# A change to a kernel

A Trainium2 kernel in raw Bass. Each change is traced through the code before it is run; then its result is given, and at the end why.

## The inputs

The reference program's inputs, by name, type and shape:

~~~text
L0_attn_X: float32 [2, 1024, 256]
L0_attn_ln_g: float32 [256]
L0_attn_ln_b: float32 [256]
L0_attn_Wq: float32 [256, 256]
L0_attn_bq: float32 [256]
L0_attn_Wk: float32 [256, 256]
L0_attn_bk: float32 [256]
L0_attn_Wv: float32 [256, 256]
L0_attn_bv: float32 [256]
L0_attn_Wo: float32 [256, 256]
L0_attn_bo: float32 [256]
L0_ffn_U: float32 [8, 256, 64]
L0_ffn_V: float32 [8, 64, 256]
L0_ffn_W1: float32 [256, 256]
L0_ffn_b1: float32 [256]
L0_ffn_W2: float32 [256, 8]
L0_ffn_b2: float32 [8]
~~~

## The kernel

This version passes the check below. Parts that the changes do not touch are left out, as marked.

~~~python
from contextlib import ExitStack
import concourse.bass as bass
from concourse import mybir
ALU = mybir.AluOpType
ACT = mybir.ActivationFunctionType
AX = mybir.AxisListType
F32 = mybir.dt.float32
F32R = mybir.dt.float32r
BF16 = mybir.dt.bfloat16
I32 = mybir.dt.int32
P = 128
HEADS = 16
DH = 16
HPG = 4
GROUPS = HEADS // HPG
VW = 32
CHUNK = 512
TPC = CHUNK // P
LN_EPS = 1e-5
MASKED = -1e30
RSQRT_MAGIC = float(0x5F3759DF)
DVE_RING, ACT_RING = 4, 3
PROBS = 3
ROWS = 3 * DH
HALF = P // 2
def max_units(chunk):
    units = []
    for t in range(chunk * TPC, (chunk + 1) * TPC):
        for k0 in range(0, (t + 1) * P, CHUNK):
            w = min(CHUNK, (t + 1) * P - k0)
            n = 2 if w <= 2 * P else 1
            units += [(t, k0, w, m, n, k0 + w == (t + 1) * P) for m in range(0, 2, n)]
    return units
def first_query(c, kt):
    return max(kt * P, c * CHUNK)
def block_of(n, chunks):
    return n // (chunks * GROUPS), n // GROUPS % chunks, n % GROUPS
def paced(items, k0, k1):
    total, at, out = sum(w for w, _ in items), 0, []
    for w, ev in items:
        out.append((k0 + (k1 - k0) * (at + w / 2) / total, ev))
        at += w
    return out
def project(b, c, ks):
    return [(0.4, ("xt", b, c, k)) for k in ks]
def finish(b, c, ks):
    ts = range(c * TPC, (c + 1) * TPC, 2)
    return ([(0.7, ("norm", b, c, k)) for k in ks] + [(1.7, ("r1", b, t)) for t in ts]
            + [(0.7, ("ln", 2, b, c, part)) for part in range(4)] + [(0.5, ("x1t", b, c, k)) for k in ks]
            + [(1.7, ("h", b, c, k)) for k in ks] + [(0.9, ("lg", b, c)), (0.1, ("weigh", b, c)), (0.9, ("alpha", b, c))])
def mixture(b, c):
    ts = range(c * TPC, (c + 1) * TPC)
    out = []
    for t in range(ts[0], ts[-1] + 3):
        out += [(1.7, ("vx", b, t))] * (t in ts) + [(0.5, ("avt", b, t - 1))] * (t - 1 in ts) + [(1.7, ("u", b, t - 2))] * (t - 2 in ts)
    out += [(0.5, ("ln", 3, b, c, 0)), (0.9, ("ln", 3, b, c, 1))]
    for i in range(2):
        out += [(0.5, ("ln", 3, b, c, 2 + i)), (0.0, ("store", b, c, i))]
    return out
def program_order(batches, chunks, parts):
    ks = range(parts)
    blocks = batches * chunks * GROUPS
    units = [max_units(c) for c in range(chunks)]
    todo = [(n, u) for n in range(blocks) for u in range(len(units[block_of(n, chunks)[1]]))]
    track = [(n, kt) for n in range(blocks) for kt in range(TPC * (block_of(n, chunks)[1] + 1))]
    begins = [track.index((n, 0)) for n in range(blocks)]
    last_kt = [TPC * (block_of(n, chunks)[1] + 1) - 1 for n in range(blocks)]
    needed = [sum(1 for m, _ in todo if m <= n) for n in range(blocks)]
    half = begins[chunks * GROUPS]
    qk1 = [(1.7, ("qk", 1, m, c, 1)) for c in range(chunks) for m in ks] + [(1.7, ("qk", 1, m, 0, 0)) for m in ks]
    ln1 = [(1.0, ("ln", 1, 1, c, part)) for c in range(chunks) for part in range(4)]
    side = paced([(1.7, ("v", 0, t)) for t in (4, 6)], 0, 2) + paced(ln1, 0.5, 5)
    side += paced([e for c in range(chunks) for e in project(1, c, ks)], 4, 6) + paced(qk1, 6, 16)
    side += paced([(1.7, ("qk", 1, m, 1, 0)) for m in ks], 17, 20)
    side += [(begins[GROUPS] + 12.0, ("load", 1, 0)), (begins[GROUPS] + 14.0, ("bo", 1, 0))]
    side += paced(finish(0, 0, ks), begins[GROUPS] + 3.5, begins[GROUPS] + 16) + paced(mixture(0, 0), begins[GROUPS] + 16, half + 0.5)
    side += paced([(1.7, ("v", 1, t)) for t in (0, 2, 4, 6)], half + 0.05, half + 5)
    side += paced(finish(0, 1, ks), half + 3.5, half + 13) + paced(mixture(0, 1), half + 13, half + 25)
    side += [(half + 14.0, ("load", 1, 1)), (half + 16.0, ("bo", 1, 1))]
    side += paced(finish(1, 0, ks), half + 25, half + 34) + paced(mixture(1, 0), half + 34, half + 47.5)
    side.sort(key=lambda e: e[0])
    order = [("load", 0, 0), ("weights", 0), ("load", 0, 1)]
    order += [("ln", 1, 0, c, part) for c in range(chunks) for part in range(4)]
# ... lines 84 to 88 left out
    def issue_max(upto):
        nonlocal issued
        while issued < min(upto, len(todo)):
            n, u = todo[issued]
            order.append(("max", n, u))
            issued += 1
            if issued in needed:
                order.append(("split", needed.index(issued)))
                due.append((issued + 2, needed.index(issued)))
            while due and issued >= due[0][0]:
                order.append(("rows", due.pop(0)[1]))
    def rows_upto(n):
        while due and due[0][1] <= n:
            order.append(("rows", due.pop(0)[1]))
    course = [(0, needed[0] + 3)] + [(begins[n] - 3.5, needed[n] + 2) for n in range(2, blocks)] + [(len(track), len(todo))]
    def target(k):
        for (k0, n0), (k1, n1) in zip(course, course[1:]):
            if k < k1:
                return n0 + (n1 - n0) * (k - k0) / (k1 - k0)
        return len(todo)
# ... lines 109 to 113 left out
                issue_max(issued + 1)
        order += [("kload", 0, g, c) for g in range(GROUPS)]
    order.append(("early", 1))
    for k in range(len(track) + 3):
        for m in range(2):
            if k < len(track):
                n, kt = track[k]
# ... lines 121 to 130 left out
            issue_max(int(target(k + (m + 1) / 2)))
            if 2 <= k < len(track) + 2 and m == 0 and track[k - 2][1] == last_kt[track[k - 2][0]]:
                order += [("drain", track[k - 2][0]), ("spread", track[k - 2][0])]
            while side and side[0][0] < k + (m + 1) / 2:
                order.append(side.pop(0)[1])
        if 0 < k <= len(track):
            order.append(("value", *track[k - 1]))
    order += [e for _, e in finish(1, chunks - 1, ks)] + [e for _, e in mixture(1, chunks - 1)]
    return order
def block_kernel(nc, x, vecs, rows, wq, wk, wv, wo, w1, w2, vt, ut, out):
    NB, S, D = x.shape
    T = S // P
    C = S // CHUNK
    KC = D // P
    E = w2.shape[1]
    ER = vt.shape[1]
    RC = ER // P
    G = GROUPS
    units = [max_units(c) for c in range(C)]
    order = program_order(NB, C, KC)
    x_v = x.rearrange("b (t p) d -> b p t d", p=P)
    out_v = out.rearrange("b (t p) d -> b p t d", p=P)
    with ExitStack() as ctx:
        def sb(name, shape, dt=F32):
            return ctx.enter_context(nc.sbuf_tensor(name, shape, dt))
        def sem(name):
            return ctx.enter_context(nc.semaphore(name))
# ... lines 158 to 164 left out
        cols = sb("cols", [P, 5, KC])
        flat = sb("flat", [P, 2 * D + E])
        ident = sb("ident", [P, P])
        ident_b = sb("ident_b", [P, P], BF16)
        mask = sb("mask", [P, P], BF16)
        x_in = sb("x_in", [P, T, D])
        x1 = sb("x1", [P, T, D])
        xt = sb("xt", [P, C, KC, CHUNK])
        qk = sb("qk", [P, 2, 2, C, KC, CHUNK])
        va = sb("va", [P, T, HEADS, DH, 2])
        stq = [sb(f"stq{g}", [P, 2, CHUNK], F32R) for g in range(G)]
        stk = [sb(f"stk{g}", [P, C, 2, CHUNK], F32R) for g in range(G)]
        pr = [sb(f"pr{i}", [P, HPG, CHUNK]) for i in range(PROBS)]
        mx = sb("mx", [P, 2, C, 2, 2, TPC])
        mhl = sb("mhl", [P, 2, 2, 2, 2, TPC], F32R)
        mrow = sb("mrow", [4 * HPG * 2, 2, P], F32R)
        av_raw = sb("av_raw", [P, 2, CHUNK])
        o_t = sb("o_t", [P, KC, 2, CHUNK])
        st6 = sb("st6", [P, 3, TPC, 6])
        mv = sb("mv", [P, 3, TPC, 2])
        nv = sb("nv", [P, 4, TPC])
        rstd = sb("rstd", [P, 3, TPC])
        lg = sb("lg", [P, C, TPC, E])
        le = sb("le", [P, C, TPC, E])
        sm = sb("sm", [P, C, TPC])
        alpha = sb("alpha", [P, C, TPC, E])
# ... lines 191 to 194 left out
        ps = ctx.enter_context(nc.psum_tensor("ps", [P, 8, CHUNK], F32))
# ... lines 196 to 198 left out
        s_w = {n: sem(f"s_w_{n}") for n in ("qk", "v", "o", "1", "2", "vt", "ut")}
# ... lines 200 to 203 left out
        s_stack_init = sem("s_stack_init")
        s_ones = sem("s_ones")
# ... lines 206 to 210 left out
        s_dve_full = sem("s_dve_full")
        s_dve_free = sem("s_dve_free")
        s_high = sem("s_high")
        s_stk = [[sem(f"s_stk{g}_{c}") for c in range(C)] for g in range(G)]
        s_stq = [sem(f"s_stq{g}") for g in range(G)]
        s_split = sem("s_split")
        s_rows = [sem(f"s_rows{i}") for i in range(2)]
        s_causal = sem("s_causal")
        s_value = sem("s_value")
        s_drain = sem("s_drain")
        s_spread = [sem(f"s_spread{i}") for i in range(2)]
        s_norm = sem("s_norm")
        s_x1 = sem("s_x1_done")
        s_logits = sem("s_logits")
        s_weighed = sem("s_weighed")
        s_y = sem("s_y")
        s_out = [sem(f"s_out{c}") for c in range(C)]
        def count(*kinds):
            return {ev: n + 1 for n, ev in enumerate(e for e in order if e[0] in kinds)}
        def count_ln(w):
            return {ev: n + 1 for n, ev in enumerate(e for e in order if e[0] == "ln" and e[1] == w and e[4] >= 2)}
        n_act = count("xt", "score", "x1t", "h", "avt")
        n_dve = count("qk", "v", "max", "rows", "r1", "lg", "vx", "u")
        n_high = count("qk")
        n_ln1, n_ln2, n_ln3 = count_ln(1), count_ln(2), count_ln(3)
        n_weigh, n_logits = count("weigh"), count("lg")
        n_split = count("split")
        n_value, n_norm = count("value"), count("norm")
        LOADS = 16 * 4
        def place(n):
            return block_of(n, C)
        def last_kt(c):
            return TPC * (c + 1) - 1
        def on_diagonal(n, kt):
            return kt >= place(n)[1] * TPC
        n_causal = {ev: n + 1 for n, ev in enumerate(e for e in order if e[0] == "value" and on_diagonal(*e[1:]))}
        dve_at, dve_before = {}, {}
        filled, at = [0] * DVE_RING, 0
        for ev in n_dve:
# ... lines 250 to 255 left out
        def act_bank(ev):
            return ps[:, DVE_RING + (n_act[ev] - 1) % ACT_RING, :]
        def dve_bank(ev):
            return ps[:, dve_at[ev], :]
        def dve_pair(ev):
            return ps[:, dve_at[ev]:dve_at[ev] + 2, :]
        def strip(i, n=ROWS):
            return slice(i * HALF, i * HALF + n)
        def probs(n, kt):
            return pr[(n_value["value", n, kt] - 1) % PROBS]
        def tile(t):
            return slice(t * P, (t + 1) * P)
        def normed(b, t):
            return x1[:, t, :] if b else pr[t // TPC][:, t % TPC // 2, t % 2 * D:(t % 2 + 1) * D]
        block = ctx.enter_context(nc.Block())
        @block.sync
        def _(sp):
            def weight(dst, src, name):
                sp.dma_start(dst, src.rearrange("(k p) n -> p k n", p=P)).then_inc(s_w[name], 16)
            for ev in order:
                kind, b = ev[:2]
# ... lines 277 to 289 left out
                if kind == "early":
                    for c in range(C):
                        sp.dma_start(x1[:, c * TPC:(c + 1) * TPC, :], x_v[b, :, c * TPC:(c + 1) * TPC, :]).then_inc(s_early[c], 16)
                    weight(w_o[:], wo, "o")
                    weight(w_1[:], w1, "1")
# ... lines 295 to 297 left out
                if kind in ("kload", "qload"):
                    _, _, g, c = ev
                    w = 1 if kind == "kload" else 0
                    sp.wait_ge(s_dve_free, n_dve["qk", b, KC - 1, c, w])
                    if kind == "kload" and b == 0 and c == 0:
                        sp.wait_ge(s_stack_init, g + 1)
                    if kind == "kload" and b:
                        sp.wait_ge(s_act_full, n_act["score", ((b - 1) * C + C - 1) * G + g, last_kt(C - 1), 1, 1])
                    if kind == "qload" and b + c:
                        n = (b * C + c - 1) * G + g
                        sp.wait_ge(s_act_full, n_act["score", n, last_kt(place(n)[1]), 1, 1])
                    done = s_stk[g][c] if kind == "kload" else s_stq[g]
                    to = stk[g][:, c] if kind == "kload" else stq[g]
                    for i in range(2):
                        head = slice((2 * g + i) * DH, (2 * g + i + 1) * DH)
                        both, one = strip(i, 2 * DH), slice(i * HALF + 2 * DH, i * HALF + ROWS)
                        if kind == "kload":
                            first, second = qk[head, 1, :, c], qk[head, 1, 0, c]
                        else:
                            high = qk[head, 0, 0, c].rearrange("p m s -> p (m s)").unsqueeze(1)
                            first, second = high.to_broadcast([DH, 2, KC * CHUNK]), qk[head, 0, 1, c]
                        sp.dma_start(to[both].bitcast(F32), first).then_inc(done, 16)
                        sp.dma_start(to[one].bitcast(F32), second).then_inc(done, 16)
                if kind == "rows":
                    n = ev[1]
                    g = place(n)[2]
                    sp.wait_ge(s_dve_free, n_dve[ev])
                    for i in range(2):
                        sp.dma_start(stq[g][i * HALF + ROWS:i * HALF + ROWS + 2].bitcast(F32),
                                     mrow[i * 4 * TPC:(i + 1) * 4 * TPC, n % 2, :].bitcast(F32)).then_inc(s_rows[n % 2], 16)
                if kind == "spread":
                    n = ev[1]
                    b, c, g = place(n)
                    sp.wait_ge(s_drain, n + 1)
                    if b + c:
                        before = divmod(b * C + c - 1, C)
                        sp.wait_ge(s_dve_full, n_dve["r1", before[0], before[1] * TPC + TPC - 2])
                    sp.dma_start(o_t[g % 2 * HALF:(g % 2 + 1) * HALF, g // 2], av_raw[:, n % 2, :]).then_inc(s_spread[n % 2], 16)
                if kind == "store":
                    _, _, c, i = ev
                    t = c * TPC + 2 * i
                    sp.wait_ge(s_y, n_ln3["ln", 3, b, c, 2 + i])
                    sp.dma_start(out_v[b, :, t:t + 2, :], x1[:, t:t + 2, :]).then_inc(s_out[c], 16)
            for c in range(C):
                sp.wait_ge(s_out[c], 16 * 2 * NB)
        @block.gpsimd
        def _(pool):
            pool.memset(ident[:], 0.0).then_inc(s_ident, 1)
            pool.wait_ge(s_ident, 1)
            pool.affine_select(out=ident[:], in_=ident[:], compare_op=ALU.not_equal, fill=1.0, base=0,
                               pattern=[[-1, P]], channel_multiplier=1).then_inc(s_ident, 1)
            for g in range(G):
                pool.memset(stk[g][:].bitcast(F32), -1.0).then_inc(s_stack_init, 1)
            pool.memset(ident_b[:], 0.0).then_inc(s_mask, 1)
            pool.memset(mask[:], 0.0).then_inc(s_mask, 1)
            pool.wait_ge(s_mask, 2)
            pool.affine_select(out=ident_b[:], in_=ident_b[:], compare_op=ALU.not_equal, fill=1.0, base=0,
                               pattern=[[-1, P]], channel_multiplier=1).then_inc(s_mask, 1)
            pool.affine_select(out=mask[:], in_=mask[:], compare_op=ALU.is_ge, fill=MASKED, base=0,
                               pattern=[[-1, P]], channel_multiplier=1).then_inc(s_mask, 1)
            pool.memset(va[:, :, :, :, 1:], 1.0).then_inc(s_ones, 1)
            for ev in order:
                kind, b = ev[:2]
                if kind == "bo":
                    c = ev[2]
                    if b + c == 0:
                        pool.wait_ge(s_flat, 16)
                    if b == 0:
                        pool.wait_ge(s_xh, n_ln1["ln", 1, 0, c, 3])
                    for t in range(c * TPC, (c + 1) * TPC):
                        if t % 2 == 0:
                            pool.wait_ge(s_x[t // 2], 16 * (b + 1))
                        pool.tensor_tensor(x_in[:, t, :], x_in[:, t, :], flat[:, D:2 * D], ALU.add).then_inc(s_bo, 1)
                if kind == "value" and ev in n_causal:
                    _, n, kt = ev
                    q0 = kt * P % CHUNK
                    blk = probs(n, kt)[:, :, q0:q0 + P]
                    pool.wait_ge(s_act_free, n_act["score", n, kt, 1, 1])
                    pool.affine_select(out=blk, in_=blk, compare_op=ALU.is_ge, fill=0.0, base=0,
                                       pattern=[[0, HPG], [1, P]], channel_multiplier=-1).then_inc(s_causal, 1)
        @block.scalar
        def _(act):
            act.wait_ge(s_cols, 16)
            nc.scalar.activation(le[:, 0, 0, 0:1], cols[:, 0, 0:1], ACT.Exp)
            for ev in order:
# ... lines 383 to 394 left out
                if kind == "qk":
                    _, _, m, c, w = ev
                    act.wait_ge(s_dve_full, n_dve[ev])
                    if b and m == 0:
                        for g in range(G):
                            act.wait_ge(s_stk[g][c] if w else s_stq[g], LOADS * (((b - 1) + 1) if w else (b - 1) * C + c + 1))
                    nc.scalar.activation(qk[:, w, 0, c, m].bitcast(F32R), dve_bank(ev),
                                         ACT.Identity, bias=cols[:, 2 + w, m:m + 1]).then_inc(s_high, 1)
                if kind == "score":
                    _, n, kt, m, i = ev
                    at0 = first_query(place(n)[1], kt) % CHUNK
                    if m == i == 0 and n_value["value", n, kt] > PROBS:
                        act.wait_ge(s_value, n_value["value", n, kt] - PROBS)
                    act.wait_ge(s_act_full, n_act[ev])
                    nc.scalar.activation(probs(n, kt)[:, 2 * i + m, at0:], act_bank(ev)[:, at0:],
                                         ACT.Exp, scale=DH ** -0.5).then_inc(s_act_free, 1)
                if kind == "drain":
                    n = ev[1]
                    act.wait_ge(s_value, n_value["value", n, last_kt(place(n)[1])])
                    if n >= 2:
                        act.wait_ge(s_spread[n % 2], 16 * (n // 2))
                    nc.scalar.activation(av_raw[:, n % 2, :], values_bank, ACT.Copy).then_inc(s_drain, 1)
                if kind == "weigh":
                    c = ev[2]
                    act.wait_ge(s_logits, n_logits["lg", b, c])
                    nc.scalar.activation(le[:, c], lg[:, c], ACT.Exp).then_inc(s_weighed, 1)
                if kind == "avt":
                    t = ev[2]
                    act.wait_ge(s_act_full, n_act[ev])
                    if t >= 2:
                        act.wait_ge(s_dve_full, n_dve["u", b, t - 2])
                    nc.scalar.activation(avt[:, t % 2, :], act_bank(ev), ACT.Copy).then_inc(s_act_free, 1)
        @block.vector
        def _(dve):
            done = [0]
            def link(ins):
                done[0] += 1
                ins.then_inc(s_dve, 1)
                dve.wait_ge(s_dve, done[0])
            def statistics(w, ts, src):
                for i, t in ts:
                    ins = nc.vector.bn_stats(st6[:, w, i, :], src(t))
                link(ins)
                for i, t in ts:
                    ins = nc.vector.bn_aggr(mv[:, w, i, :], st6[:, w, i, :])
                link(ins)
            def make_rstd(w):
                v, i, yy, t = (nv[:, n, :] for n in range(4))
                link(nc.vector.tensor_scalar(v, mv[:, w, :, 1], LN_EPS, None, ALU.add))
                link(nc.vector.tensor_scalar(i.bitcast(I32), v.bitcast(I32), 1, None, ALU.logical_shift_right))
                link(nc.vector.tensor_scalar(yy.bitcast(I32), i.bitcast(I32), -1.0, RSQRT_MAGIC, ALU.mult, ALU.add))
                for step in range(3):
                    link(nc.vector.tensor_tensor(t, yy, yy, ALU.mult))
                    link(nc.vector.scalar_tensor_tensor(i, t, -0.5, v, ALU.mult, ALU.mult))
                    dst = rstd[:, w, :] if step == 2 else yy
                    link(nc.vector.scalar_tensor_tensor(dst, i, 1.5, yy, ALU.add, ALU.mult))
            def normalize(w, ts, dst, src, done_):
                for i, t in ts:
                    ins = nc.vector.tensor_scalar(dst(t), src(t), mv[:, w, i, 0:1], rstd[:, w, i:i + 1], ALU.subtract, ALU.mult)
                ins.then_inc(done_, 1)
            def residual(t):
                return x_in[:, t, :]
            def mixed(t):
                return x1[:, t, :]
            for ev in order:
                kind, b = ev[:2]
                if kind == "ln":
# ... lines 462 to 477 left out
                    elif w == 2:
                        if part == 2 and b == 0:
                            dve.wait_ge(s_act_full, n_act["xt", 1, c, KC - 1])
                        if part == 2 and b:
                            dve.wait_ge(s_out[c], 16 * 2 * b)
                        normalize(1, ts, mixed, residual, s_x1)
                    else:
                        normalize(2, ts, mixed, mixed, s_y)
                if kind == "qk":
                    _, _, m, c, w = ev
                    if n_high[ev] == 1:
                        dve.wait_ge(s_cols, 16)
                        dve.wait_ge(s_flat, 16)
                    dve.wait_ge(s_high, n_high[ev])
                    nc.vector.scalar_tensor_tensor(
                        qk[:, w, 1, c, m].bitcast(F32R), dve_bank(ev), cols[:, 2 + w, m:m + 1],
                        qk[:, w, 0, c, m], ALU.add, ALU.subtract).then_inc(s_dve_free, 1)
                if kind == "v":
                    t = ev[2]
                    dve.wait_ge(s_dve_full, n_dve[ev])
                    if b:
                        dve.wait_ge(s_value, n_value["value", b * C * G - 1, last_kt(C - 1)])
                    nc.vector.tensor_tensor(
                        va[:, t:t + 2, :, :, 0],
                        dve_bank(ev).rearrange("p (t h d) -> p t h d", t=2, h=HEADS),
                        flat[:, 0:D].rearrange("p (h d) -> p h d", h=HEADS).unsqueeze(1).to_broadcast([P, 2, HEADS, DH]),
                        ALU.add).then_inc(s_dve_free, 1)
                if kind == "max":
                    _, n, u = ev
# ... lines 507 to 509 left out
                    if u == 0 and n >= 2:
                        dve.wait_ge(s_split, n_split["split", n - 2])
                    dst = mx[:, n % 2, k0 // CHUNK, :, m:m + heads, t % TPC]
                    src = dve_pair(ev)[:, :, 0:heads * w].rearrange("p i (m k) -> p i m k", k=w)
                    nc.vector.tensor_reduce(dst, src, AX.X, ALU.max).then_inc(s_dve_free, 1)
                    newest = n_dve[ev]
                if kind == "split":
                    n = ev[1]
                    dve.wait_ge(s_dve_free, newest)
                    whole = mx[:, n % 2, 0]
                    for part in range(place(n)[1]):
                        link(nc.vector.tensor_tensor(whole, whole, mx[:, n % 2, part + 1], ALU.max))
                    if n >= 2:
                        dve.wait_ge(s_dve_full, n_dve["rows", n - 2])
                    link(nc.vector.tensor_copy(mhl[:, n % 2, :, 0], whole))
                    nc.vector.tensor_tensor(mhl[:, n % 2, :, 1], whole, mhl[:, n % 2, :, 0].bitcast(F32),
                                            ALU.subtract).then_inc(s_split, 1)
                if kind == "rows":
                    n = ev[1]
                    dve.wait_ge(s_dve_full, n_dve[ev])
                    if n >= 2:
                        dve.wait_ge(s_rows[n % 2], 32 * (n // 2))
                    nc.vector.tensor_copy(mrow[:, n % 2, :], dve_bank(ev)[0:4 * HPG * 2, 0:P]).then_inc(s_dve_free, 1)
                if kind == "norm":
                    _, _, c, k = ev
                    for n in range((b * C + c) * G + 2 * k, (b * C + c) * G + 2 * k + 2):
                        dve.wait_ge(s_spread[n % 2], 16 * (n // 2 + 1))
                    link(nc.vector.reciprocal(o_t[:, k, 1, :], o_t[:, k, 1, :]))
                    nc.vector.tensor_tensor(o_t[:, k, 0, :], o_t[:, k, 0, :], o_t[:, k, 1, :], ALU.mult).then_inc(s_norm, 1)
                if kind == "r1":
                    t = ev[2]
                    dve.wait_ge(s_dve_full, n_dve[ev])
                    dve.wait_ge(s_bo, b * T + t + 2)
                    nc.vector.tensor_tensor(x_in[:, t:t + 2, :], dve_bank(ev).rearrange("p (t d) -> p t d", t=2),
                                            x_in[:, t:t + 2, :], ALU.add).then_inc(s_dve_free, 1)
                if kind == "lg":
                    c = ev[2]
                    dve.wait_ge(s_dve_full, n_dve[ev])
                    b2 = flat[:, 2 * D:].unsqueeze(1).to_broadcast([P, TPC, E])
                    nc.vector.tensor_tensor(lg[:, c], dve_bank(ev)[:, 0:TPC * E].rearrange("p (t e) -> p t e", t=TPC), b2,
                                            ALU.add).then_inc(s_dve_free, 1)
                    dve.wait_ge(s_dve_free, n_dve[ev])
                    link(nc.vector.tensor_reduce(sm[:, c], lg[:, c], AX.X, ALU.max))
# ... lines 553 to 576 left out
        def _(pe):
            def take_act(ev):
                if n_act[ev] > ACT_RING:
                    pe.wait_ge(s_act_free, n_act[ev] - ACT_RING)
                return act_bank(ev)
            def take_dve(ev):
                if dve_before[ev]:
                    pe.wait_ge(s_dve_free, dve_before[ev])
                return dve_bank(ev)
            def weights(name, b, n=16):
                if b == 0:
                    pe.wait_ge(s_w[name], n)
            def product(out_, lhs, rhs, n):
                for k in range(n):
                    last = nc.tensor.matmul(out_, lhs(k), rhs(k), start=(k == 0), stop=(k == n - 1))
                return last
            pe.wait_ge(s_ident, 2)
            for ev in order:
# ... lines 595 to 621 left out
                if kind == "max":
# ... lines 623 to 625 left out
                    if u == 0:
                        pe.wait_ge(s_stq[g], LOADS * (b * C + c + 1))
                        for i in range(c + 1):
                            pe.wait_ge(s_stk[g][i], LOADS * (b + 1))
                        if n == 0:
                            pe.wait_ge(s_mask, 4)
                    take_dve(ev)
                    banks = dve_pair(ev)
                    for m in range(heads):
                        for i in range(2):
                            last = nc.tensor.matmul(banks[:, i, m * w:(m + 1) * w], stq[g][strip(i), m0 + m, tile(t % TPC)],
                                                    stk[g][strip(i), k0 // CHUNK, m0 + m, 0:w], start=(m == 0),
                                                    stop=(m == heads - 1 and not diagonal))
                    if diagonal:
                        for i in range(2):
                            last = nc.tensor.matmul(banks[:, i, 0:heads * w].rearrange("p (m k) -> p m k", k=w)[:, :, w - P:],
                                                    ident_b[:], mask[:].unsqueeze(1).to_broadcast([P, heads, P]),
                                                    start=False, stop=True)
                    last.then_inc(s_dve_full, 1)
                if kind == "rows":
                    n = ev[1]
                    pe.wait_ge(s_split, n_split["split", n])
                    nc.tensor.transpose(take_dve(ev)[0:4 * HPG * 2, 0:P],
                                        mhl[:, n % 2].rearrange("p i a m t -> p (i a m t)").bitcast(F32),
                                        ident[:]).then_inc(s_dve_full, 1)
                if kind == "score":
                    _, n, kt, m, i = ev
                    b, c, g = place(n)
                    at0 = first_query(c, kt) % CHUNK
                    if i == 0:
                        if kt == 0 and m == 0:
                            if n == 0:
                                pe.wait_ge(s_stack_init, G)
                            pe.wait_ge(s_rows[n % 2], 32 * (n // 2 + 1))
                        take_act(("score", n, kt, m, 1))
                    bank = take_act(ev)
                    nc.tensor.matmul(bank[:, at0:], stk[g][strip(i, ROWS + 2), kt // TPC, m, tile(kt % TPC)],
                                     stq[g][strip(i, ROWS + 2), m, at0:],
                                     start=True, stop=True).then_inc(s_act_full, 1)
                if kind == "value":
                    _, n, kt = ev
                    b, c, g = place(n)
                    at0 = first_query(c, kt) % CHUNK
                    if ev in n_causal:
                        pe.wait_ge(s_causal, n_causal[ev])
                    else:
                        pe.wait_ge(s_act_free, n_act["score", n, kt, 1, 1])
                    if n_value[ev] == 1:
                        pe.wait_ge(s_ones, 1)
                    if g == 0:
                        pe.wait_ge(s_dve_free, n_dve["v", b, kt // 2 * 2])
# ... lines 677 to 724 left out
def kernel(**inputs):
# ... lines 726 to 730 left out
    D = x.shape[-1]
    n = D // P
    def by_pairs(v):
        return v.reshape(-1, HEADS // HPG, 2, n, DH).transpose(0, 3, 1, 2, 4).reshape(v.shape)
    def by_partition(v):
        return v.reshape(n, P).T
# ... lines 737 to 748 left out
    for name, v in ins.items():
        v = np.ascontiguousarray(v)
        arrays[f"in_{name}"] = v
        args.append(nc.dram_tensor(f"in_{name}", v.shape, mybir.dt.from_np(v.dtype), kind="ExternalInput").ap())
    out = nc.dram_tensor("out_y", x.shape, mybir.dt.from_np(x.dtype), kind="ExternalOutput").ap()
# ... lines 754 to 757 left out
~~~

## The check

Each version is built for the chip and then run in the instruction-level simulator with its race detector on. The run must end, and the outputs must be finite and agree with the reference within bounds. A version can fail by a data race, a semaphore race, a deadlock, NaN or inf, wrong values, a read of memory that it has not written, or a refusal by the build. The simulator fills memory that was never written with NaN and refuses most reads of bytes that still belong to an earlier tile.

## Change 1, to the kernel above

~~~diff
--- before.py
+++ after.py
@@ -5,7 +5,6 @@
 ACT = mybir.ActivationFunctionType
 AX = mybir.AxisListType
 F32 = mybir.dt.float32
-F32R = mybir.dt.float32r
 BF16 = mybir.dt.bfloat16
 I32 = mybir.dt.int32
 P = 128
@@ -21,8 +20,9 @@
 RSQRT_MAGIC = float(0x5F3759DF)
 DVE_RING, ACT_RING = 4, 3
 PROBS = 3
-ROWS = 3 * DH
-HALF = P // 2
+TERMS, PARTS = 6, 3
+ROWS = TERMS * DH
+RES = 3
 def max_units(chunk):
     units = []
     for t in range(chunk * TPC, (chunk + 1) * TPC):
@@ -56,6 +56,20 @@
     out += [(0.5, ("ln", 3, b, c, 0)), (0.9, ("ln", 3, b, c, 1))]
     for i in range(2):
         out += [(0.5, ("ln", 3, b, c, 2 + i)), (0.0, ("store", b, c, i))]
+    return out
+def with_parts(order):
+    out, pending, age = [], None, 0
+    for ev in order:
+        if pending and ev[0] in ("kload", "qload"):
+            out.append(pending)
+            pending = None
+        out.append(ev)
+        age += 1
+        if pending and (ev[0] == "qk" or age > 3):
+            out.append(pending)
+            pending = None
+        if ev[0] == "qk":
+            pending, age = ("part", *ev[1:]), 0
     return out
 def program_order(batches, chunks, parts):
     ks = range(parts)
@@ -147,7 +161,7 @@
     RC = ER // P
     G = GROUPS
     units = [max_units(c) for c in range(C)]
-    order = program_order(NB, C, KC)
+    order = with_parts(program_order(NB, C, KC))
     x_v = x.rearrange("b (t p) d -> b p t d", p=P)
     out_v = out.rearrange("b (t p) d -> b p t d", p=P)
     with ExitStack() as ctx:
@@ -170,14 +184,16 @@
         x_in = sb("x_in", [P, T, D])
         x1 = sb("x1", [P, T, D])
         xt = sb("xt", [P, C, KC, CHUNK])
-        qk = sb("qk", [P, 2, 2, C, KC, CHUNK])
+        qk = sb("qk", [P, 2, C, PARTS, KC, CHUNK], BF16)
+        res = sb("res", [P, RES, CHUNK])
         va = sb("va", [P, T, HEADS, DH, 2])
-        stq = [sb(f"stq{g}", [P, 2, CHUNK], F32R) for g in range(G)]
-        stk = [sb(f"stk{g}", [P, C, 2, CHUNK], F32R) for g in range(G)]
+        stq = [sb(f"stq{g}", [P, HPG, CHUNK], BF16) for g in range(G)]
+        stk = [sb(f"stk{g}", [P, C, HPG, CHUNK], BF16) for g in range(G)]
         pr = [sb(f"pr{i}", [P, HPG, CHUNK]) for i in range(PROBS)]
         mx = sb("mx", [P, 2, C, 2, 2, TPC])
-        mhl = sb("mhl", [P, 2, 2, 2, 2, TPC], F32R)
-        mrow = sb("mrow", [4 * HPG * 2, 2, P], F32R)
+        mres = sb("mres", [P, 2, 2, TPC])
+        mhl = sb("mhl", [P, 2, PARTS, 2, 2, TPC], BF16)
+        mrow = sb("mrow", [PARTS * HPG * TPC, 2, P], BF16)
         av_raw = sb("av_raw", [P, 2, CHUNK])
         o_t = sb("o_t", [P, KC, 2, CHUNK])
         st6 = sb("st6", [P, 3, TPC, 6])
@@ -211,6 +227,8 @@
         s_dve_full = sem("s_dve_full")
         s_dve_free = sem("s_dve_free")
         s_high = sem("s_high")
+        s_mid = sem("s_mid")
+        s_low = sem("s_low")
         s_stk = [[sem(f"s_stk{g}_{c}") for c in range(C)] for g in range(G)]
         s_stq = [sem(f"s_stq{g}") for g in range(G)]
         s_split = sem("s_split")
@@ -231,12 +249,12 @@
             return {ev: n + 1 for n, ev in enumerate(e for e in order if e[0] == "ln" and e[1] == w and e[4] >= 2)}
         n_act = count("xt", "score", "x1t", "h", "avt")
         n_dve = count("qk", "v", "max", "rows", "r1", "lg", "vx", "u")
-        n_high = count("qk")
+        n_high, n_part = count("qk"), count("part")
         n_ln1, n_ln2, n_ln3 = count_ln(1), count_ln(2), count_ln(3)
         n_weigh, n_logits = count("weigh"), count("lg")
         n_split = count("split")
         n_value, n_norm = count("value"), count("norm")
-        LOADS = 16 * 4
+        LOADS = 16 * 6
         def place(n):
             return block_of(n, C)
         def last_kt(c):
@@ -259,8 +277,6 @@
             return ps[:, dve_at[ev], :]
         def dve_pair(ev):
             return ps[:, dve_at[ev]:dve_at[ev] + 2, :]
-        def strip(i, n=ROWS):
-            return slice(i * HALF, i * HALF + n)
         def probs(n, kt):
             return pr[(n_value["value", n, kt] - 1) % PROBS]
         def tile(t):
@@ -298,9 +314,7 @@
                 if kind in ("kload", "qload"):
                     _, _, g, c = ev
                     w = 1 if kind == "kload" else 0
-                    sp.wait_ge(s_dve_free, n_dve["qk", b, KC - 1, c, w])
-                    if kind == "kload" and b == 0 and c == 0:
-                        sp.wait_ge(s_stack_init, g + 1)
+                    sp.wait_ge(s_low, n_part["part", b, KC - 1, c, w])
                     if kind == "kload" and b:
                         sp.wait_ge(s_act_full, n_act["score", ((b - 1) * C + C - 1) * G + g, last_kt(C - 1), 1, 1])
                     if kind == "qload" and b + c:
@@ -310,21 +324,19 @@
                     to = stk[g][:, c] if kind == "kload" else stq[g]
                     for i in range(2):
                         head = slice((2 * g + i) * DH, (2 * g + i + 1) * DH)
-                        both, one = strip(i, 2 * DH), slice(i * HALF + 2 * DH, i * HALF + ROWS)
-                        if kind == "kload":
-                            first, second = qk[head, 1, :, c], qk[head, 1, 0, c]
-                        else:
-                            high = qk[head, 0, 0, c].rearrange("p m s -> p (m s)").unsqueeze(1)
-                            first, second = high.to_broadcast([DH, 2, KC * CHUNK]), qk[head, 0, 1, c]
-                        sp.dma_start(to[both].bitcast(F32), first).then_inc(done, 16)
-                        sp.dma_start(to[one].bitcast(F32), second).then_inc(done, 16)
+                        heads = slice(2 * i, 2 * i + 2)
+                        own = qk[head, w, c].rearrange("p n m s -> p n (m s)")
+                        row = 0
+                        for part_of_q, parts_of_k in ((0, 3), (1, 2), (2, 1)):
+                            rows_ = slice(row, row + parts_of_k * DH)
+                            row = rows_.stop
+                            src = own[:, 0:parts_of_k] if w else own[:, part_of_q:part_of_q + 1].to_broadcast([DH, parts_of_k, KC * CHUNK])
+                            sp.dma_start(to[rows_, heads], src).then_inc(done, 16)
                 if kind == "rows":
                     n = ev[1]
                     g = place(n)[2]
                     sp.wait_ge(s_dve_free, n_dve[ev])
-                    for i in range(2):
-                        sp.dma_start(stq[g][i * HALF + ROWS:i * HALF + ROWS + 2].bitcast(F32),
-                                     mrow[i * 4 * TPC:(i + 1) * 4 * TPC, n % 2, :].bitcast(F32)).then_inc(s_rows[n % 2], 16)
+                    sp.dma_start(stq[g][ROWS:ROWS + PARTS], mrow[:, n % 2, :]).then_inc(s_rows[n % 2], 16)
                 if kind == "spread":
                     n = ev[1]
                     b, c, g = place(n)
@@ -332,7 +344,7 @@
                     if b + c:
                         before = divmod(b * C + c - 1, C)
                         sp.wait_ge(s_dve_full, n_dve["r1", before[0], before[1] * TPC + TPC - 2])
-                    sp.dma_start(o_t[g % 2 * HALF:(g % 2 + 1) * HALF, g // 2], av_raw[:, n % 2, :]).then_inc(s_spread[n % 2], 16)
+                    sp.dma_start(o_t[g % 2 * (P // 2):(g % 2 + 1) * (P // 2), g // 2], av_raw[:, n % 2, :]).then_inc(s_spread[n % 2], 16)
                 if kind == "store":
                     _, _, c, i = ev
                     t = c * TPC + 2 * i
@@ -346,8 +358,6 @@
             pool.wait_ge(s_ident, 1)
             pool.affine_select(out=ident[:], in_=ident[:], compare_op=ALU.not_equal, fill=1.0, base=0,
                                pattern=[[-1, P]], channel_multiplier=1).then_inc(s_ident, 1)
-            for g in range(G):
-                pool.memset(stk[g][:].bitcast(F32), -1.0).then_inc(s_stack_init, 1)
             pool.memset(ident_b[:], 0.0).then_inc(s_mask, 1)
             pool.memset(mask[:], 0.0).then_inc(s_mask, 1)
             pool.wait_ge(s_mask, 2)
@@ -356,6 +366,10 @@
             pool.affine_select(out=mask[:], in_=mask[:], compare_op=ALU.is_ge, fill=MASKED, base=0,
                                pattern=[[-1, P]], channel_multiplier=1).then_inc(s_mask, 1)
             pool.memset(va[:, :, :, :, 1:], 1.0).then_inc(s_ones, 1)
+            pool.wait_ge(s_ones, 1)
+            for g in range(G):
+                pool.memset(stk[g][ROWS:ROWS + PARTS], -1.0).then_inc(s_stack_init, 1)
+                pool.wait_ge(s_stack_init, g + 1)
             for ev in order:
                 kind, b = ev[:2]
                 if kind == "bo":
@@ -368,6 +382,16 @@
                         if t % 2 == 0:
                             pool.wait_ge(s_x[t // 2], 16 * (b + 1))
                         pool.tensor_tensor(x_in[:, t, :], x_in[:, t, :], flat[:, D:2 * D], ALU.add).then_inc(s_bo, 1)
+                if kind == "part":
+                    _, _, m, c, w = ev
+                    pool.wait_ge(s_mid, n_part[ev])
+                    pool.tensor_tensor(qk[:, w, c, 2, m], res[:, n_part[ev] % RES], qk[:, w, c, 1, m],
+                                       ALU.subtract).then_inc(s_low, 1)
+                if kind == "norm":
+                    _, _, c, k = ev
+                    for n in range((b * C + c) * G + 2 * k, (b * C + c) * G + 2 * k + 2):
+                        pool.wait_ge(s_spread[n % 2], 16 * (n // 2 + 1))
+                    pool.tensor_tensor(o_t[:, k, 0, :], o_t[:, k, 0, :], o_t[:, k, 1, :], ALU.divide).then_inc(s_norm, 1)
                 if kind == "value" and ev in n_causal:
                     _, n, kt = ev
                     q0 = kt * P % CHUNK
@@ -398,8 +422,12 @@
                     if b and m == 0:
                         for g in range(G):
                             act.wait_ge(s_stk[g][c] if w else s_stq[g], LOADS * (((b - 1) + 1) if w else (b - 1) * C + c + 1))
-                    nc.scalar.activation(qk[:, w, 0, c, m].bitcast(F32R), dve_bank(ev),
+                    nc.scalar.activation(qk[:, w, c, 0, m], dve_bank(ev),
                                          ACT.Identity, bias=cols[:, 2 + w, m:m + 1]).then_inc(s_high, 1)
+                if kind == "part":
+                    _, _, m, c, w = ev
+                    act.wait_ge(s_dve_free, n_dve["qk", b, m, c, w])
+                    nc.scalar.activation(qk[:, w, c, 1, m], res[:, n_part[ev] % RES], ACT.Copy).then_inc(s_mid, 1)
                 if kind == "score":
                     _, n, kt, m, i = ev
                     at0 = first_query(place(n)[1], kt) % CHUNK
@@ -489,9 +517,11 @@
                         dve.wait_ge(s_cols, 16)
                         dve.wait_ge(s_flat, 16)
                     dve.wait_ge(s_high, n_high[ev])
+                    if n_high[ev] > RES:
+                        dve.wait_ge(s_low, n_high[ev] - RES)
                     nc.vector.scalar_tensor_tensor(
-                        qk[:, w, 1, c, m].bitcast(F32R), dve_bank(ev), cols[:, 2 + w, m:m + 1],
-                        qk[:, w, 0, c, m], ALU.add, ALU.subtract).then_inc(s_dve_free, 1)
+                        res[:, n_high[ev] % RES], dve_bank(ev), cols[:, 2 + w, m:m + 1],
+                        qk[:, w, c, 0, m], ALU.add, ALU.subtract).then_inc(s_dve_free, 1)
                 if kind == "v":
                     t = ev[2]
                     dve.wait_ge(s_dve_full, n_dve[ev])
@@ -521,21 +551,16 @@
                         link(nc.vector.tensor_tensor(whole, whole, mx[:, n % 2, part + 1], ALU.max))
                     if n >= 2:
                         dve.wait_ge(s_dve_full, n_dve["rows", n - 2])
-                    link(nc.vector.tensor_copy(mhl[:, n % 2, :, 0], whole))
-                    nc.vector.tensor_tensor(mhl[:, n % 2, :, 1], whole, mhl[:, n % 2, :, 0].bitcast(F32),
-                                            ALU.subtract).then_inc(s_split, 1)
+                    link(nc.vector.tensor_copy(mhl[:, n % 2, 0], whole))
+                    link(nc.vector.tensor_tensor(mres[:], whole, mhl[:, n % 2, 0], ALU.subtract))
+                    link(nc.vector.tensor_copy(mhl[:, n % 2, 1], mres[:]))
+                    nc.vector.tensor_tensor(mhl[:, n % 2, 2], mres[:], mhl[:, n % 2, 1], ALU.subtract).then_inc(s_split, 1)
                 if kind == "rows":
                     n = ev[1]
                     dve.wait_ge(s_dve_full, n_dve[ev])
                     if n >= 2:
-                        dve.wait_ge(s_rows[n % 2], 32 * (n // 2))
-                    nc.vector.tensor_copy(mrow[:, n % 2, :], dve_bank(ev)[0:4 * HPG * 2, 0:P]).then_inc(s_dve_free, 1)
-                if kind == "norm":
-                    _, _, c, k = ev
-                    for n in range((b * C + c) * G + 2 * k, (b * C + c) * G + 2 * k + 2):
-                        dve.wait_ge(s_spread[n % 2], 16 * (n // 2 + 1))
-                    link(nc.vector.reciprocal(o_t[:, k, 1, :], o_t[:, k, 1, :]))
-                    nc.vector.tensor_tensor(o_t[:, k, 0, :], o_t[:, k, 0, :], o_t[:, k, 1, :], ALU.mult).then_inc(s_norm, 1)
+                        dve.wait_ge(s_rows[n % 2], 16 * (n // 2))
+                    nc.vector.tensor_copy(mrow[:, n % 2, :], dve_bank(ev)[0:PARTS * HPG * TPC, 0:P]).then_inc(s_dve_free, 1)
                 if kind == "r1":
                     t = ev[2]
                     dve.wait_ge(s_dve_full, n_dve[ev])
@@ -633,8 +658,8 @@
                     banks = dve_pair(ev)
                     for m in range(heads):
                         for i in range(2):
-                            last = nc.tensor.matmul(banks[:, i, m * w:(m + 1) * w], stq[g][strip(i), m0 + m, tile(t % TPC)],
-                                                    stk[g][strip(i), k0 // CHUNK, m0 + m, 0:w], start=(m == 0),
+                            last = nc.tensor.matmul(banks[:, i, m * w:(m + 1) * w], stq[g][0:ROWS, 2 * i + m0 + m, tile(t % TPC)],
+                                                    stk[g][0:ROWS, k0 // CHUNK, 2 * i + m0 + m, 0:w], start=(m == 0),
                                                     stop=(m == heads - 1 and not diagonal))
                     if diagonal:
                         for i in range(2):
@@ -645,9 +670,8 @@
                 if kind == "rows":
                     n = ev[1]
                     pe.wait_ge(s_split, n_split["split", n])
-                    nc.tensor.transpose(take_dve(ev)[0:4 * HPG * 2, 0:P],
-                                        mhl[:, n % 2].rearrange("p i a m t -> p (i a m t)").bitcast(F32),
-                                        ident[:]).then_inc(s_dve_full, 1)
+                    nc.tensor.matmul(take_dve(ev)[0:PARTS * HPG * TPC, 0:P], mhl[:, n % 2].rearrange("p a i m t -> p (a i m t)"),
+                                     ident_b[:], start=True, stop=True).then_inc(s_dve_full, 1)
                 if kind == "score":
                     _, n, kt, m, i = ev
                     b, c, g = place(n)
@@ -656,11 +680,11 @@
                         if kt == 0 and m == 0:
                             if n == 0:
                                 pe.wait_ge(s_stack_init, G)
-                            pe.wait_ge(s_rows[n % 2], 32 * (n // 2 + 1))
+                            pe.wait_ge(s_rows[n % 2], 16 * (n // 2 + 1))
                         take_act(("score", n, kt, m, 1))
                     bank = take_act(ev)
-                    nc.tensor.matmul(bank[:, at0:], stk[g][strip(i, ROWS + 2), kt // TPC, m, tile(kt % TPC)],
-                                     stq[g][strip(i, ROWS + 2), m, at0:],
+                    nc.tensor.matmul(bank[:, at0:], stk[g][0:ROWS + PARTS, kt // TPC, 2 * i + m, tile(kt % TPC)],
+                                     stq[g][0:ROWS + PARTS, 2 * i + m, at0:],
                                      start=True, stop=True).then_inc(s_act_full, 1)
                 if kind == "value":
                     _, n, kt = ev
~~~

### Trace

1. Hunks in order.
- Constants: `F32R`, `HALF` go; `TERMS, PARTS = 6, 3`, `ROWS` = 96, `RES = 3`.
- `with_parts` inserts a `part` event for each `qk` event.
- Buffers: `qk` to bf16 with three parts; new `res`, `mres`; `stq`, `stk`, `mhl`, `mrow` to bf16 with new shapes.
- Semaphores `s_mid`, `s_low`; count `n_part`; `LOADS` = 96; `strip` removed.
- SP: loads wait on `s_low`, six DMAs each; one `rows` DMA; `spread` spells `P // 2`.
- Pool: whole-stack memset replaced by rows 96:99; new `part` and `norm`.
- ACT: `qk` output and new `part`. DVE: `qk` into `res`, a three-part `split`, `rows` shape; `norm` removed.
- PE: max and score operands use 0:96 and 0:99; `rows` becomes a matmul; `s_rows` counts of 16.

2. Space. HEADS·DH = 256 gives KC = 2. Per chunk, `qk` was 2·2·2·512·4 = 16384 bytes and is now 2·3·2·512·2 = 12288. `res` adds 6144. Each `stq` stays 4096 (4·512·2 against 2·512·4), and `stk` likewise. With two chunks, the sum falls by about 2 KiB. The other growth is tens of bytes.

3. Are parts numbered as their qk events are? `with_parts` holds one `pending`. On qk2 with part1 pending, it appends qk2, then part1, then sets pending to part2. A load flushes pending before itself; otherwise it leaves after four events. Parts therefore come in qk order, so `n_part` of a part equals `n_high` of its qk, and both `% RES` indices name the same slot. No part is lost, since qk events are not last in `order`.

4. The `res` ring. qk1 writes slot 1, qk2 slot 2, qk3 slot 0. qk4 writes slot 1 after `dve.wait_ge(s_low, n_high[ev] - RES)`, that is `s_low >= 1`. Pool increments `s_low` after its subtract of part1, and that subtract waited for `s_mid >= 1`, so ACT's read is also finished. At qk10 the wait is 7, the last user of slot 1. ACT reads slot k after `s_dve_free` reaches that qk's count, incremented by the very instruction that fills the slot.

5. Can this close a cycle? ACT does qk_k, then part_k after DVE's qk_k; DVE's qk_(k+3) needs Pool's part_k. Each dependency points to an earlier event in `order`, or to an earlier phase of the same event. Pool can be held by `bo`, `value` or `norm`. `value` waits for its score, issued earlier. `norm` waits for spreads. For n = 3 the drain and spread come at track position begins[4]+1, before `finish(0, 0)` opens at +3.5. Spread 4, at about +9, waits for the second `r1`, paced at about 3.5 + 12.5·3.95/13.9 ≈ 7.05. That order holds too. Loads wait for `part` with m = KC-1, whose part is flushed before the load. Lines 84 to 88, 109 to 113 and 121 to 130 are left out and place some of the events; nothing printed in the chain of `qk` and `part` points forward.

6. Do the three new DMA pieces cover the rows, and do q and k pair? Rows are 0:48, 48:80, 80:96. For k, the source is [16, 3, 1024] into [48, 2, 512], so flat order gives row = 3d + part. For q, the broadcast [16, 3, 1024] places q part 0 of d at the same three rows. The products are q0(k0+k1+k2), q1(k0+k1), q2·k0. The omitted products are at about the third part's scale relative to the whole, near fp32 rounding. `heads` 2i:2i+2 takes m along 1024, so head 2i+m agrees with the matmuls' `2 * i + m` and with `probs(n, kt)[:, 2 * i + m, ...]`. Source and destination are both bf16, so HWDGE performs no cast. A repeated source is allowed, and the destination steps partitions only in dim 0.

7. Counts: two i times three DMAs times 16 = 96 = `LOADS`. PE waits 96·(b·C+c+1) for q and 96·(b+1) for k; ACT uses the same constant before rewriting `qk`. The next load on each semaphore waits for scores that themselves followed the full count, so increments from two loads never mix.

8. The memset moved. `kload` lost its wait on `s_stack_init`: can the memset overwrite a load? It touches partitions 96:99; loads write 0:96. The max reads 0:96 only. Score reads 0:99 after `pe.wait_ge(s_stack_init, G)` and after `s_rows`. No uninitialised row remains. Partition 96 is a quadrant start.

9. Split. `whole` is read after `s_dve_free` and links. mhl0, `mres`, mhl1 are each linked before their reader; the last writes mhl2 and increments `s_split`. `mhl[:, n % 2]` is protected by the wait for rows n-2. `mres` has one slot: could split n overwrite it while split n-1's last subtract reads? DVE's `rows` n-1 comes two maxes after split n-1, and a block has at least six units (1+1+2+2 for c = 0). That event waits for PE's matmul, which waited for `s_split` n-1. The order is carried by semaphores.

10. Rows. `mhl[:, n % 2]` flattens to 48 columns in order a, i, m, t. The bf16 matmul with `ident_b` gives [48, 128] in fp32 PSUM, one nonzero product per output, hence exact. `ident_b` is complete because PE waited `s_mask >= 4` at the first max. `mrow` [48, 128] goes flat into `stq[g][96:99]`: 6144 = 3·4·512, with row a, head 2i+m, query t·128+p. One DMA gives 16, matching `16 * (n // 2)` and `16 * (n // 2 + 1)`. A rows DMA beside a max read touches different partitions. The rows multiply the -1 fill, so the maximum is subtracted in all three parts.

11. PSUM. For each bank i the first max matmul has start at m = 0; m = 1 uses other columns with bits clear and overwrites, as the Trainium skill describes for one group in a bank. The mask then accumulates. K = 96 or 99 raises no row-tile conflict, since everything starts at partition 0.

12. Norm on Pool. The removed DVE block took the `s_spread` waits along; Pool now has them, so its reads follow the DMAs. `s_norm` still gains one per event in order. PE's wait on it is left out. The next spread waits for `r1`, which consumes the normalized data. Both operands and the output are SBUF fp32, in place element by element; GpSimd sees no PSUM. The Trainium skill does not say whether `ALU.divide` is implemented there; it is a plain two-input elementwise form. Denominators are sums of exponentials that include the maximum, so not zero.

13. Operands of the chain. DVE reads one PSUM input, one bf16 SBUF input and a column; ACT writes bf16 to SBUF; Pool subtracts bf16 from fp32 into bf16 SBUF. Rewrites of `qk` in batch 1 follow ACT's wait for all four groups' loads at m = 0, and ACT's part and Pool's part follow that. Uses of `F32R`, `HALF` or `strip` in left-out lines cannot be seen; every printed use is replaced.

14. Weighing. No printed line yields a fault. The riskiest new access is the `res` ring across three engines, closed by `dve.wait_ge(s_low, n_high[ev] - RES)`. The residual risks are the divide on Pool and unseen lines. The version is expected to pass.

Verdict before the run: it passes the check (chance of passing: 82 in 100).

### Result

The version was refused by the build.

~~~text
AssertionError: tensor_tensor on nc.gpsimd: divide with in0 dt.float32, in1 dt.float32 and out dt.float32 has no Pool-engine datapath: with a floating-point out the Pool engine runs only pow, or add, subtract and mult on floating-point inputs (neuron-cc: NCC_IBIR766 "the Pool engine only supports pow/add/subtract/mult for float TensorTensor", or NCC_IXCG966 / NCC_IXCG083 when in0 is a 32- or 64-bit integer); use nc.vector.tensor_tensor
  line 778, in kernel: block_kernel(nc, *args, out)
  line 355, in block_kernel: @block.gpsimd
  line 394, in _: pool.tensor_tensor(o_t[:, k, 0, :], o_t[:, k, 0, :], o_t[:, k, 1, :], ALU.divide).then_inc(s_norm, 1)
~~~

## Trying a fix

The build refuses `tensor_tensor` on `nc.gpsimd`: with `divide`, two float32 inputs and a float32 output, the Pool engine has no datapath. For a floating-point output it runs only pow, or add, subtract and mult on floating-point inputs. The refused line is the last one of the `norm` branch that the change moved to Pool, where `ALU.divide` replaced DVE's `reciprocal` and multiply. Step 12 saw the doubt but took the form for an ordinary elementwise one. A repair has to form the quotient on an engine that can, after both `s_spread` waits, and increment `s_norm` once per event. DVE did exactly this in the passing kernel, so that branch returns there. Splitting it between DVE and Pool would need another wait between them. Pool's other printed `tensor_tensor` calls only add or subtract.

~~~diff
--- before.py
+++ after.py
@@ -388,9 +388,4 @@
                     pool.tensor_tensor(qk[:, w, c, 2, m], res[:, n_part[ev] % RES], qk[:, w, c, 1, m],
                                        ALU.subtract).then_inc(s_low, 1)
-                if kind == "norm":
-                    _, _, c, k = ev
-                    for n in range((b * C + c) * G + 2 * k, (b * C + c) * G + 2 * k + 2):
-                        pool.wait_ge(s_spread[n % 2], 16 * (n // 2 + 1))
-                    pool.tensor_tensor(o_t[:, k, 0, :], o_t[:, k, 0, :], o_t[:, k, 1, :], ALU.divide).then_inc(s_norm, 1)
                 if kind == "value" and ev in n_causal:
                     _, n, kt = ev
@@ -562,4 +557,10 @@
                         dve.wait_ge(s_rows[n % 2], 16 * (n // 2))
                     nc.vector.tensor_copy(mrow[:, n % 2, :], dve_bank(ev)[0:PARTS * HPG * TPC, 0:P]).then_inc(s_dve_free, 1)
+                if kind == "norm":
+                    _, _, c, k = ev
+                    for n in range((b * C + c) * G + 2 * k, (b * C + c) * G + 2 * k + 2):
+                        dve.wait_ge(s_spread[n % 2], 16 * (n // 2 + 1))
+                    link(nc.vector.reciprocal(o_t[:, k, 1, :], o_t[:, k, 1, :]))
+                    nc.vector.tensor_tensor(o_t[:, k, 0, :], o_t[:, k, 0, :], o_t[:, k, 1, :], ALU.mult).then_inc(s_norm, 1)
                 if kind == "r1":
                     t = ev[2]
~~~

No Pool instruction divides any more. DVE waits for both spreads, links the reciprocal before the multiply reads it, and still adds one to `s_norm` per event, so no count or buffer changes. The three bf16 parts, the `res` ring and Pool's `part` work stay. The refusal came before the ACT, DVE and PE blocks were built, so a type, a race or a precision fault there may still be hidden; the printed shapes and waits look sound. Chance of passing: 82 in 100.

The patched version passed the check.

The run confirms that the build accepts the `norm` work on DVE and that the rest of change 1 passes the check with it; the patched version was not run on a chip. The patch cures the fault for the check and adds no order beyond the passing kernel's. It gives up Pool's share of the normalization. No other printed Pool operation needs mending.

## Why change 1 failed

The deciding rule is the one that the build states: an operation's legality on Pool depends on the engine, the ALU operation and the dtypes together, so a legal shape in SBUF is not enough. `o_t` is declared with the default `F32`, which puts this quotient under the floating-point rule. Before the change, DVE's linked reciprocal and `ALU.mult` kept these lines legal. No semaphore value or schedule plays a part.

On a chip. The build refuses this version, so no program exists and nothing reaches a chip.

The trace in hindsight. Step 12 went wrong. It met the deciding line, called the divide "a plain two-input elementwise form", and went on to the size of the denominators. That took a legal shape and a legal memory as proof of a legal operation. Step 14 then named the `res` ring as the riskiest access and listed the divide only as a residual risk. Its statement "No printed line yields a fault" was false: the printed divide line is the fault.

The printed code gave a warning. The working kernel divided by a DVE reciprocal and a multiply, and the other printed Pool `tensor_tensor` calls used add or subtract. The change brought in an ALU operation that appears nowhere else in the printed code, on an engine where the division had not been done.

Step 13 checked the operands of the `part` chain but no operation code of `norm`. The orders that steps 4 and 8 derive for the `res` ring and the moved memset hold, and the patched version relies on both. Step 6 misjudged one size, which has no bearing on the result: each omitted product (q1·k2, q2·k1, q2·k2) has a second small factor besides a third part, so it lies well below the third part's scale, not at about it.

To carry over. When a change moves arithmetic to Pool, check the ALU operation itself against the engine and the dtypes, besides shapes and memories: with a floating-point output, `tensor_tensor` there runs only pow, or add, subtract and mult on floating-point inputs, so divide is refused.
